# Semaphore waits that could evaluate to zero inside hardware loops: the x2 hand-over between VectorE and GpSimd, and a first expert pair taken out of the loop

A Trainium2 kernel in raw Bass, reviewed for correctness before it was run.

## The reference

~~~python
import numpy as np
import jax
import jax.numpy as jnp
def _softmax(x, axis=-1):
    return jax.nn.softmax(x, axis=axis)
def _gelu(x):
    return jax.nn.gelu(x, approximate=True)
def _silu(x):
    return jax.nn.silu(x)
def _sigmoid(x):
    return jax.nn.sigmoid(x)
def _layernorm(x, axis=-1, eps=1e-05):
    m = jnp.mean(x, axis=axis, keepdims=True)
    v = jnp.var(x, axis=axis, keepdims=True)
    return (x - m) / jnp.sqrt(v + eps)
def _scatter_add(tgt, idx, src, axis=0):
    return tgt.at[idx].add(src)
def _segment_sum(src, seg, n):
    return jax.ops.segment_sum(src, seg, n)
kernel_name = 'mk_decoder_postln_d1_seqx_r4_727fcc'
def setup_inputs(seed: int=0):
    np.random.seed(seed)
    _w = jnp.asarray
    def _rec_inputs():
        import jax
        import jax.numpy as jnp
        _rk = jax.random.key(seed)
        x = -0.0002928 + 1 * jax.random.normal(jax.random.fold_in(_rk, 1), (8, 256, 256), jnp.float32)
        _lenS = 256 - jax.random.randint(jax.random.fold_in(_rk, 7), (8,), 0, max(1, 256 // 4) + 1, jnp.int32)
        _lenS2 = 256 - jax.random.randint(jax.random.fold_in(_rk, 8), (8,), 0, max(1, 256 // 4) + 1, jnp.int32)
        _ctx_1024P = jax.random.normal(jax.random.fold_in(_rk, 11), (8, 16, 256), jnp.float32)
        _ctx_1024c = jax.random.dirichlet(jax.random.fold_in(_rk, 511), 0.3 * jnp.ones((16,), jnp.float32), (8, 256))
        _ctx_1024t = jnp.einsum('bsk,bkd->bsd', _ctx_1024c, _ctx_1024P)
        _ctx_1024t = _ctx_1024t * jax.lax.rsqrt(jnp.mean(jnp.square(_ctx_1024t)) + 1e-12) * 0.953939
        ctx_1024 = -1.39393e-06 + 0.999914 * (_ctx_1024t + 0.3 * jax.random.normal(jax.random.fold_in(_rk, 611), (8, 256, 256), jnp.float32))
        return (x, ctx_1024)
    x, ctx_1024 = _rec_inputs()
    def _L0_attn_setup():
        import jax, jax.numpy as jnp
        import numpy as np
        B, T, D = (2, 512, 256)
        H, W = (16, 64)
        HD = D // H
        key = jax.random.key(seed)
        ks = jax.random.split(key, 5)
        s = 0.02
        return {'x': jax.random.normal(ks[0], (B, T, D), dtype=jnp.float32), 'Wqkv': jax.random.normal(ks[1], (3 * D, D), dtype=jnp.float32) * s, 'bqkv': jax.random.normal(ks[2], (3 * D,), dtype=jnp.float32) * s, 'Wo': jax.random.normal(ks[3], (D, D), dtype=jnp.float32) * s, 'bo': jax.random.normal(ks[4], (D,), dtype=jnp.float32) * s}
    _L0_attn_all = _L0_attn_setup()
    _L0_attn_in = {k: v for k, v in _L0_attn_all.items() if k in ('Wqkv', 'bqkv', 'Wo', 'bo')}
    del _L0_attn_all
    def _L0_xattn_setup():
        import jax, jax.numpy as jnp
        import numpy as np
        NUM_HEADS = 16
        EMBED = 256
        ATTN = 256
        HEAD_DIM = ATTN // NUM_HEADS
        NEG = -2.0 ** 32 + 1.0
        LN_EPS = 1e-05
        def _layer_norm(x, gamma, beta):
            mu = jnp.mean(x, axis=-1, keepdims=True)
            var = jnp.mean(jnp.square(x - mu), axis=-1, keepdims=True)
            return (x - mu) * jax.lax.rsqrt(var + LN_EPS) * gamma + beta
        key = jax.random.key(seed)
        ks = jax.random.split(key, 12)
        B, S = (2, 512)
        scale_in = 1.0 / np.sqrt(EMBED)
        return {'query': jax.random.normal(ks[0], (B, S, EMBED), jnp.float32), 'key': jax.random.normal(ks[1], (B, S, EMBED), jnp.float32), 'value': jax.random.normal(ks[2], (B, S, EMBED), jnp.float32), 'Wq': jax.random.normal(ks[3], (EMBED, ATTN), jnp.float32) * scale_in, 'bq': jnp.zeros((ATTN,), jnp.float32), 'Wk': jax.random.normal(ks[4], (EMBED, ATTN), jnp.float32) * scale_in, 'bk': jnp.zeros((ATTN,), jnp.float32), 'Wv': jax.random.normal(ks[5], (EMBED, ATTN), jnp.float32) * scale_in, 'bv': jnp.zeros((ATTN,), jnp.float32), 'gamma': jnp.ones((ATTN,), jnp.float32), 'beta': jnp.zeros((ATTN,), jnp.float32)}
    _L0_xattn_all = _L0_xattn_setup()
    _L0_xattn_in = {k: v for k, v in _L0_xattn_all.items() if k in ('Wq', 'bq', 'Wk', 'bk', 'Wv', 'bv', 'gamma', 'beta')}
    del _L0_xattn_all
    def _L0_ffn_setup():
        import jax, jax.numpy as jnp
        import numpy as np
        NUM_GROUPS = 2
        EXPERT_CAPACITY = 160
        NUM_SELECTED = 2
        key = jax.random.key(seed)
        k1, k2, k3, k4 = jax.random.split(key, 4)
        B, S, H, E, F = (4, 512, 256, 8, 1024)
        return {'input_emb': jax.random.normal(k1, (B, S, H), dtype=jnp.float32), 'w_router': jax.random.normal(k2, (H, E), dtype=jnp.float32) * 0.02, 'wi': jax.random.normal(k3, (E, H, F), dtype=jnp.float32) * 0.02, 'wo': jax.random.normal(k4, (E, F, H), dtype=jnp.float32) * 0.02}
    _L0_ffn_all = _L0_ffn_setup()
    _L0_ffn_in = {k: v for k, v in _L0_ffn_all.items() if k in ('w_router', 'wi', 'wo')}
    del _L0_ffn_all
    return {'x': x, 'ctx_1024': ctx_1024, 'L0_attn_Wqkv': _L0_attn_in['Wqkv'], 'L0_attn_bqkv': _L0_attn_in['bqkv'], 'L0_attn_Wo': _L0_attn_in['Wo'], 'L0_attn_bo': _L0_attn_in['bo'], 'L0_xattn_Wq': _L0_xattn_in['Wq'], 'L0_xattn_bq': _L0_xattn_in['bq'], 'L0_xattn_Wk': _L0_xattn_in['Wk'], 'L0_xattn_bk': _L0_xattn_in['bk'], 'L0_xattn_Wv': _L0_xattn_in['Wv'], 'L0_xattn_bv': _L0_xattn_in['bv'], 'L0_xattn_gamma': _L0_xattn_in['gamma'], 'L0_xattn_beta': _L0_xattn_in['beta'], 'L0_ffn_w_router': _L0_ffn_in['w_router'], 'L0_ffn_wi': _L0_ffn_in['wi'], 'L0_ffn_wo': _L0_ffn_in['wo']}
def reference(x, ctx_1024, L0_attn_Wqkv, L0_attn_bqkv, L0_attn_Wo, L0_attn_bo, L0_xattn_Wq, L0_xattn_bq, L0_xattn_Wk, L0_xattn_bk, L0_xattn_Wv, L0_xattn_bv, L0_xattn_gamma, L0_xattn_beta, L0_ffn_w_router, L0_ffn_wi, L0_ffn_wo):
    import jax
    import jax.numpy as jnp
    def _L0_attn_ref(x, Wqkv, bqkv, Wo, bo):
        import jax, jax.numpy as jnp
        import numpy as np
        B, T, D = (2, 512, 256)
        H, W = (16, 64)
        HD = D // H
        b, t, d = x.shape
        qkv = x @ Wqkv.T + bqkv
        qkv = qkv.reshape(b, t, 3, H, HD)
        q = jnp.transpose(qkv[:, :, 0], (0, 2, 1, 3))
        k = jnp.transpose(qkv[:, :, 1], (0, 2, 1, 3))
        v = jnp.transpose(qkv[:, :, 2], (0, 2, 1, 3))
        scores = jnp.einsum('bhid,bhjd->bhij', q, k) / jnp.sqrt(jnp.float32(HD))
        i = jnp.arange(t)[:, None]
        j = jnp.arange(t)[None, :]
        mask = (j <= i) & (j >= i - (W - 1))
        scores = jnp.where(mask, scores, -jnp.inf)
        probs = jax.nn.softmax(scores, axis=-1)
        y = jnp.einsum('bhij,bhjd->bhid', probs, v)
        y = jnp.transpose(y, (0, 2, 1, 3)).reshape(b, t, d)
        return y @ Wo.T + bo
    def _L0_xattn_ref(query, key, value, Wq, bq, Wk, bk, Wv, bv, gamma, beta):
        import jax, jax.numpy as jnp
        import numpy as np
        NUM_HEADS = 16
        EMBED = 256
        ATTN = 256
        HEAD_DIM = ATTN // NUM_HEADS
        NEG = -2.0 ** 32 + 1.0
        LN_EPS = 1e-05
        def _layer_norm(x, gamma, beta):
            mu = jnp.mean(x, axis=-1, keepdims=True)
            var = jnp.mean(jnp.square(x - mu), axis=-1, keepdims=True)
            return (x - mu) * jax.lax.rsqrt(var + LN_EPS) * gamma + beta
        B, S, _ = query.shape
        H, D = (NUM_HEADS, HEAD_DIM)
        q = jax.nn.relu(query @ Wq + bq)
        k = jax.nn.relu(key @ Wk + bk)
        v = jax.nn.relu(value @ Wv + bv)
        qh = q.reshape(B, S, H, D)
        kh = k.reshape(B, S, H, D)
        vh = v.reshape(B, S, H, D)
        scores = jnp.einsum('bqhd,bkhd->bhqk', qh, kh) / jnp.sqrt(jnp.float32(D))
        causal = jnp.tril(jnp.ones((S, S), jnp.bool_))
        scores = jnp.where(causal[None, None], scores, jnp.float32(NEG))
        probs = jax.nn.softmax(scores, axis=-1)
        out = jnp.einsum('bhqk,bkhd->bqhd', probs, vh).reshape(B, S, H * D)
        out = out + q
        return _layer_norm(out, gamma, beta)
    def _L0_ffn_ref(input_emb, w_router, wi, wo):
        import jax, jax.numpy as jnp
        import numpy as np
        NUM_GROUPS = 2
        EXPERT_CAPACITY = 160
        NUM_SELECTED = 2
        B, S, H = input_emb.shape
        E = w_router.shape[1]
        G = NUM_GROUPS
        T = B * S // G
        C = EXPERT_CAPACITY
        K = NUM_SELECTED
        x = input_emb.reshape(G, T, H)
        router_logits = jnp.einsum('gth,he->gte', x.astype(jnp.float32), w_router.astype(jnp.float32))
        router_probs = jax.nn.softmax(router_logits, axis=-1)
        gate, idx = jax.lax.top_k(router_probs, K)
        mask = jax.nn.one_hot(idx, E, dtype=jnp.float32)
        mask_kt = jnp.swapaxes(mask, 1, 2).reshape(G, K * T, E)
        pos = jnp.cumsum(mask_kt, axis=1) * mask_kt - 1.0
        pos = jnp.swapaxes(pos.reshape(G, K, T, E), 1, 2)
        disp_k = jax.nn.one_hot(pos, C, dtype=jnp.float32) * mask[..., None]
        dispatch = disp_k.sum(axis=2)
        combine = jnp.einsum('gtk,gtkec->gtec', gate, disp_k)
        expert_in = jnp.einsum('gtec,gth->egch', dispatch, x)
        h = jax.nn.relu(jnp.einsum('egch,ehf->egcf', expert_in, wi))
        expert_out = jnp.einsum('egcf,efh->egch', h, wo)
        y = jnp.einsum('gtec,egch->gth', combine, expert_out)
        return y.reshape(B, S, H)
    x = _layernorm(x + _L0_attn_ref(x, L0_attn_Wqkv, L0_attn_bqkv, L0_attn_Wo, L0_attn_bo), axis=-1)
    x = _layernorm(x + _L0_xattn_ref(x, ctx_1024, ctx_1024, L0_xattn_Wq, L0_xattn_bq, L0_xattn_Wk, L0_xattn_bk, L0_xattn_Wv, L0_xattn_bv, L0_xattn_gamma, L0_xattn_beta), axis=-1)
    x = _layernorm(x + _L0_ffn_ref(x, L0_ffn_w_router, L0_ffn_wi, L0_ffn_wo), axis=-1)
    return x
_drawn_inputs = setup_inputs
def setup_inputs(seed=0):
    import zlib
    import numpy as np
    out = dict(_drawn_inputs(seed))
    spreads = {'L0_xattn_bq': (0.0, 0.1),
     'L0_xattn_bk': (0.0, 2.0),
     'L0_xattn_bv': (0.0, 0.1),
     'L0_xattn_gamma': (1.0, 0.2),
     'L0_xattn_beta': (0.0, 0.1)}
    factors = {'L0_attn_bqkv': 5.039}
    for name, (base, spread) in spreads.items():
        noise = np.random.default_rng([zlib.crc32(name.encode()), seed]).standard_normal(out[name].shape)
        drawn = base * np.exp(spread * noise) if base else spread * noise
        out[name] = jnp.asarray(drawn.astype(out[name].dtype))
    for name, factor in factors.items():
        out[name] = (out[name] * factor).astype(out[name].dtype)
    return out
~~~

## The kernel before

This version passed the check below.

Parts that the change does not touch are left out, as marked.

~~~python
from contextlib import ExitStack
import concourse.bass as bass
from concourse import mybir
F32 = mybir.dt.float32
BF16 = mybir.dt.bfloat16
U32 = mybir.dt.uint32
ALU = mybir.AluOpType
ACT = mybir.ActivationFunctionType
AX = mybir.AxisListType.X
P = 128
B, T, D = 8, 256, 256
H, HD, WIN = 16, 16, 64
C = D // P
STEP_B = 2
ST = STEP_B * T
STEPS = B // STEP_B
TT = ST // P
QT = T // P
NT = B * QT
G = H // 4
Q_SLOTS = (0, 1, 0, 1, 2, 0)
K_SLOTS = (0, 0, 1, 1, 0, 2)
KR = 6 * HD
MR = 3
KEYS0 = {"s": 192, "c": 256}
E, TOPK, CAP, F = 8, 2, 160, 1024
GROUPS = 2
GT = NT // GROUPS
SLOTS = GROUPS * CAP
FC = F // P
FULL = SLOTS // P
REST = SLOTS - FULL * P
BAD = 4096.0
NEG = -3.0e38
EPS = 1e-5
PROLOGUE = (
# ... lines 37 to 42 left out
LOOP = (
# ... lines 44 to 53 left out
EPILOGUE = (
# ... lines 55 to 60 left out
WORK_JOBS = {"SF": 8, "CK": 4, "CV": 2, "CQ": 4, "M": 1, "Y1s": 2, "Y1c": 3, "Y2": 1, "Y3": 1, "R": 2, "W": 9}
WB = 2
W_LOADS = 10
def jobs_of(seg):
    return WORK_JOBS[seg[0] + seg[1] if seg[0] == "Y1" else seg[0]]
XB = 6
PAIR_JOBS = [(kind, i, n) for i in range(2) for kind, count in (("h", FC), ("y", FULL + 1)) for n in range(count)]
PER_BANK = [len(PAIR_JOBS[b::XB]) for b in range(XB)]
# ... lines 69 to 74 left out
class WorkTurns:
# ... lines 76 to 89 left out
    def at(self, phase, seg, j):
# ... lines 91 to 96 left out
        return b, n
def wait(eng, sem, value):
    if not isinstance(value, int) or value > 0:
        eng.wait_ge(sem, value)
def attention_and_experts(nc: bass.Bass, a, out):
    turns = WorkTurns()
    with ExitStack() as ctx:
        def sb(name, shape, dt=F32):
            return ctx.enter_context(nc.sbuf_tensor(name, shape, dt))
        def sem(name):
            return ctx.enter_context(nc.semaphore(name))
        work = [ctx.enter_context(nc.psum_tensor(f"work{i}", [P, 512], F32)) for i in range(WB)]
        nat = [ctx.enter_context(nc.psum_tensor(f"nat{i}", [P, 512], F32)) for i in range(2)]
        byk = [ctx.enter_context(nc.psum_tensor(f"byk{i}", [P, 512], F32)) for i in range(2)]
        pv = ctx.enter_context(nc.psum_tensor("pv", [P, 512], F32))
        spare = ctx.enter_context(nc.psum_tensor("spare", [P, 512], F32))
# ... lines 113 to 127 left out
        wr = sb("wr", [P, C, 8])
        xres = sb("xres", [P, NT, D])
        xin = sb("xin", [P, TT, D])
        ctxin = sb("ctxin", [P, TT, D])
# ... lines 132 to 139 left out
        ARENA_U = H * ST // 2
# ... lines 141 to 158 left out
        newton = sb("newton", [P, QT])
        eps = sb("eps", [P, 1])
        x1 = sb("x1", [P, TT, D])
        x2 = sb("x2", [P, QT, D])
        x2T = sb("x2T", [P, C, T])
        logits = sb("logits", [P, NT, E])
# ... lines 165 to 167 left out
        NM = GROUPS * E * TOPK * GT
# ... lines 169 to 184 left out
        WI, WO, HT_, XE, XET = C * F, FC * D, FC * SLOTS, (FULL + 1) * D, C * SLOTS
# ... lines 186 to 192 left out
        YE = FULL * D + P
# ... lines 194 to 196 left out
        part_dram = {k: nc.dram_tensor(f"part_{k}", [D, 3, ST], BF16).ap() for k in ("sq", "sk", "cq", "ck")}
        m_dram = nc.dram_tensor("m_rows", [MR, H, T], BF16).ap()
        x_dram = nc.dram_tensor("expert_x", [E * SLOTS, D], F32).ap()
        y_dram = nc.dram_tensor("expert_y", [E * SLOTS + 1, D], F32).ap()
        cleared = sem("cleared"); zeros_ready = sem("zeros_ready"); routed = sem("routed")
        diff_ready = sem("diff_ready"); expd_ready = sem("expd_ready"); choice_ready = sem("choice_ready")
        counted = sem("counted"); put_done = sem("put_done"); got_sem = [sem(f"got{i}") for i in range(NT // QT)]
        wi_in = [sem(f"wi_in{i}") for i in range(2)]; wo_in = [sem(f"wo_in{i}") for i in range(2)]
        xe_in = [sem(f"xe_in{i}") for i in range(2)]
        ex_full = [sem(f"ex_full{i}") for i in range(XB + C)]
        ex_free = [sem(f"ex_free{i}") for i in range(XB + C)]
        y_stored = [sem(f"y_stored{i}") for i in range(2)]
        out_ready = sem("out_ready"); out_stored = [sem(f"out_stored{i}") for i in range(2)]
        w_in = sem("w_in"); w_in2 = sem("w_in2"); x_in = sem("x_in"); ctx_in = sem("ctx_in")
        consts = sem("consts"); ones_ready = sem("ones_ready");
        work_full = [sem(f"work_full{i}") for i in range(WB)]
        work_free = [sem(f"work_free{i}") for i in range(WB)]
        nat_full = [sem(f"nat_full{i}") for i in range(2)]
        nat_free = [sem(f"nat_free{i}") for i in range(2)]
        byk_full = [sem(f"byk_full{i}") for i in range(2)]
        pv_full = sem("pv_full")
        yT_ready = sem("yT_ready")
        xin_ready = sem("xin_ready"); xb_ready = sem("xb_ready")
        split = {"q": sem("split_q"), "k": sem("split_k")}
        stored = {"q": sem("stored_q"), "k": sem("stored_k")}
        stacked = {k: sem(f"stacked_{k}") for k in ("sq", "sk", "cq", "ck")}
        v_ready = sem("v_ready")
        mp_ready = sem("mp_ready")
        m_stored = sem("m_stored"); m_rows = sem("m_rows")
        exp_ready = sem("exp_ready")
        x1_ready = sem("x1_ready"); x2_ready = sem("x2_ready")
        x2_saved = sem("x2_saved")
        var_ready = sem("var_ready"); rstd_ready = sem("rstd_ready"); lnv_ready = sem("lnv_ready")
        dve_seq = sem("dve_seq"); pool_seq = sem("pool_seq")
        done = sem("done")
        def unit(step, layer, b):
            return step * 4 + (b if layer == "s" else 2 + b)
        def norms_before(step, layer, b):
            return step * 6 + (b if layer == "s" else 2 + 2 * b)
        def walk(handlers, fori):
            def run(plan, phase, s_step, c_step):
                for seg in plan:
                    f = handlers.get(seg[0])
                    if f is not None:
                        step = c_step if len(seg) > 1 and seg[1] == "c" else s_step
                        f(phase, seg, step, *seg[1:])
            run(PROLOGUE, ("pro", 0), 0, 0)
            with fori(0, STEPS - 1) as it:
                if "begin" in handlers:
                    handlers["begin"]()
                run(LOOP, ("loop", it), it + 1, it)
            if "begin" in handlers:
                handlers["begin"]()
            run(EPILOGUE, ("epi", 0), STEPS, STEPS - 1)
        def emptied(eng, phase, seg, *jobs):
            for j in jobs:
                b, n = turns.at(phase, seg, j)
                eng.wait_ge(work_free[b], n + 1)
        banks8 = [*work, *nat, *byk, pv, spare]
        def experts(eng, pair):
            with eng.Fori(0, E // 2 - 1) as it:
                pair(it, False)
            pair(E // 2 - 1, True)
        def ex_result(eng, job, it):
            b, n = expert_turn(job, it)
            eng.wait_ge(ex_free[b], n + 1)
        block = ctx.enter_context(nc.Block())
        @block.sync
        def _(sp):
            x_v = a["x"].rearrange("b (t p) d -> p (b t) d", p=P)
            sp.dma_start(xin[:, :, :], x_v[:, 0:TT, :]).then_inc(x_in, 16)
            wload = arena[:, 0:6 * D].rearrange("p (m d) -> p m d", m=6)
            sp.dma_start(wload, a["L0_attn_Wqkv"].rearrange("(m p) d -> p m d", p=P)).then_inc(w_in, 16)
            sp.dma_start(arena[:, 6 * D:8 * D].rearrange("p (m d) -> p m d", m=2),
                         a["L0_attn_Wo"].rearrange("(m p) d -> p m d", p=P)).then_inc(w_in, 16)
            sp.dma_start(bias_rows[0:2 * C, :], a["L0_attn_bqkv"][0:2 * D].rearrange("(m p) -> m p", p=P)).then_inc(w_in, 16)
            for n, b_in in enumerate("qk"):
                sp.dma_start(bias_rows[(2 + n) * C:(3 + n) * C, :], a[f"L0_xattn_b{b_in}"].rearrange("(m p) -> m p", p=P))\
                    .then_inc(w_in, 16)
            for dst, src in ((bv["s"], a["L0_attn_bqkv"][2 * D:3 * D]), (bv["c"], a["L0_xattn_bv"]), (bo, a["L0_attn_bo"]),
                             (gamma, a["L0_xattn_gamma"]), (beta, a["L0_xattn_beta"])):
                sp.dma_start(dst[:, :], src.partition_broadcast(P)).then_inc(w_in, 16)
            for i in range(1, STEPS):
                sp.dma_start(xres[:, i * TT:(i + 1) * TT, :], x_v[:, i * TT:(i + 1) * TT, :]).then_inc(x_in, 16)
            for n in "qkv":
                sp.dma_start(wc[n][:, :, :], a[f"L0_xattn_W{n}"].rearrange("(c p) n -> p c n", p=P)).then_inc(w_in2, 16)
            sp.dma_start(wr[:, :, :], a["L0_ffn_w_router"].rearrange("(c p) e -> p c e", p=P)).then_inc(w_in2, 16)
            sp.wait_ge(zeros_ready, 1)
            sp.dma_start(x_dram.rearrange("(n p) d -> p n d", p=P),
                         zeros[:, :].unsqueeze(1).broadcast_to([P, E * SLOTS // P, D])).then_inc(cleared, 16)
# ... lines 287 to 294 left out
            def stack_side(layer, side, step, waits):
# ... lines 296 to 299 left out
                sp.wait_ge(split[side], is_split)
                wait(sp, stacked[key], was_loaded)
                sp.dma_start(part_dram[key].rearrange("(c p) s t -> p c s t", p=P), parts[side][:, :, :, :])\
                    .then_inc(stored[side], 16)
                for s, v in waits:
                    wait(sp, s, v)
                sp.wait_ge(stored[side], is_stored)
                slots = Q_SLOTS if side == "q" else K_SLOTS
# ... lines 308 to 312 left out
            def SF(ph, seg, step):
                sp.dma_start(ctxin[:, :, :], ctx_v[:, bass.ds(step * TT, TT), :]).then_inc(ctx_in, 16)
                stack_side("s", "q", step, unit_used("s", step))
                if isinstance(step, int):
# ... lines 317 to 321 left out
            def M(ph, seg, step, layer, b):
                were_loaded, are_stored = held(unit(step, layer, b) * 16, unit(step, layer, b) * 16 + 16)
                emptied(sp, ph, seg, 0)
                wait(sp, m_rows, were_loaded)
                sp.dma_start(m_dram.rearrange("m h t -> (m h) t"), mT[:, :]).then_inc(m_stored, 16)
                sp.wait_ge(m_stored, are_stored)
                sp.dma_start(stack[layer + "q"][KR:KR + MR, :, b * T:(b + 1) * T], m_dram).then_inc(m_rows, 16)
            walk({"SF": SF, "CQ": CQ, "M": M}, sp.Fori)
            sp.wait_ge(pv_full, 2 * B * G)
            wi_v = a["L0_ffn_wi"].rearrange("e (c p) f -> p e c f", p=P)
            wo_v = a["L0_ffn_wo"].rearrange("e (c p) d -> p e c d", p=P)
            def load_weights(e, i):
                sp.dma_start(wi[i], wi_v[:, bass.ds(e, 1), :, :].rearrange("p e c f -> p (e c) f")).then_inc(wi_in[i], 16)
                sp.dma_start(wo[i], wo_v[:, bass.ds(e, 1), :, :].rearrange("p e c f -> p (e c) f")).then_inc(wo_in[i], 16)
            def load_tokens(e, i):
                sp.dma_start(xe[i][:, 0:FULL, :], x_dram[bass.ds(e * SLOTS, FULL * P), :].rearrange("(t p) d -> p t d", p=P))\
                    .then_inc(xe_in[i], 16)
                sp.dma_start(xe[i][0:REST, FULL, :], x_dram[bass.ds(e * SLOTS + FULL * P, REST), :]).then_inc(xe_in[i], 16)
            for i in range(2):
                load_weights(i, i)
            sp.wait_ge(put_done, NT * TOPK * 16)
            for i in range(2):
                load_tokens(i, i)
            def pair(it, last):
                for i in range(2):
                    e = it * 2 + i
                    for n in range(FULL + 1):
                        ex_result(sp, ("y", i, n), it)
                    sp.dma_start(y_dram[bass.ds(e * SLOTS, FULL * P), :].rearrange("(t p) d -> p t d", p=P),
                                 ye[i][:, 0:FULL * D].rearrange("p (t d) -> p t d", t=FULL)).then_inc(y_stored[i], 16)
                    for n in range(2):
                        sp.dma_start(y_dram[bass.ds(e * SLOTS + FULL * P, REST), n * P:(n + 1) * P],
                                     ye[i][n * REST:(n + 1) * REST, FULL * D:YE]).then_inc(y_stored[i], 16)
                    if not last:
                        load_weights(e + 2, i)
                        load_tokens(e + 2, i)
            experts(sp, pair)
            out_v = out.rearrange("b (t p) d -> p (b t) d", p=P)
            for n in range(NT // QT):
# ... lines 361 to 365 left out
        def _(pe):
            def work_job(phase, seg, j, emit):
                b, n = turns.at(phase, seg, j)
                wait(pe, work_free[b], n)
                emit(work[b]).then_inc(work_full[b], 1)
            def transposes(bank, srcs):
# ... lines 372 to 419 left out
            def CQ(ph, seg, step):
                pe.wait_ge(x1_ready, (step + 1) * STEP_B)
                chunks_in(ph, seg, x1)
                emptied(pe, ph, seg, 0, 1)
                for m in range(C):
                    work_job(ph, seg, C + m, lambda bank: by_feature(bank, wc["q"], m))
            def bank_scores(bank, full, mask, pairs):
                n = mask.shape[1] * mask.shape[2]
                nc.tensor.matmul(bank[:, 0:n], identb[:, :], mask[:, :, :].rearrange("p a b -> p (a b)"), start=True, stop=False)
                w = mask.shape[2]
                for i, (lhsT, rhs) in enumerate(pairs):
                    last = nc.tensor.matmul(bank[:, i * w:(i + 1) * w], lhsT, rhs, start=False, stop=(i == len(pairs) - 1))
                last.then_inc(full, 1)
            def N(ph, seg, step, layer, b, g):
# ... lines 434 to 437 left out
                U = unit(step, layer, b)
# ... lines 439 to 442 left out
                for i, (mask, heads, q0, k0) in enumerate(banks):
                    job = 3 * g + i
                    wait(pe, nat_free[job % 2], U * 6 + job // 2)
                    bank_scores(nat[job % 2], nat_full[job % 2], mask,
                                [(q[0:KR, h, q0:q0 + P], k[0:KR, h, k0:k0 + mask.shape[2]]) for h in heads])
# ... lines 448 to 455 left out
            def product_v(ph, step, U, layer, b, g):
# ... lines 457 to 459 left out
                elif g == 0:
                    pe.wait_ge(v_ready, (step + 1) * 2)
                wait(pe, yT_ready, U * G + g)
                for kt in range(QT):
                    for j in range(4):
# ... lines 465 to 470 left out
            def T_(ph, seg, step, layer, b, g):
                q, k = stack[layer + "q"], stack[layer + "k"]
                U = unit(step, layer, b)
# ... lines 474 to 480 left out
                for i, (mask, heads, k0, q0, w) in enumerate(banks):
                    job = 3 * g + i
                    wait(pe, exp_ready, U * (3 * G) + job - 1)
                    bank_scores(byk[job % 2], byk_full[job % 2], mask,
                                [(k[0:KR + MR, h, k0:k0 + P], q[0:KR + MR, h, q0:q0 + w]) for h in heads])
# ... lines 486 to 489 left out
            def Y1(ph, seg, step, layer, b):
                U = unit(step, layer, b)
# ... lines 492 to 510 left out
            def R(ph, seg, step, layer, b):
                pe.wait_ge(x2_ready, step * STEP_B + b + 1)
                work_job(ph, seg, 0, lambda bank: transposes(
                    bank, [x2[:, t, c * P:(c + 1) * P] for c in range(C) for t in range(QT)]))
                emptied(pe, ph, seg, 0)
                def router(bank):
# ... lines 517 to 522 left out
            pe.wait_ge(consts, 2)
            walk({"SF": SF, "CK": CK, "CV": CV, "CQ": CQ, "N": N, "M": M, "T": T_, "Y1": Y1, "Y2": Y2, "Y3": Y3, "R": R}, pe.Fori)
            pe.wait_ge(choice_ready, 1)
            pe.wait_ge(consts, 2)
            nc.tensor.matmul(spare[:, 0:NM], tri[:, :], choice[:, :], start=True, stop=True)
            nc.tensor.matmul(spare[:, NM:2 * NM], onesb[:, :], choice[:, :], start=False, stop=True, skip_group_check=True)\
                .then_inc(counted, 1)
            emptied(pe, ("epi", 0), ("R", "c", 1), 0, 1)
# ... lines 531 to 533 left out
            def ex_job(job, it, emit):
                b, n = expert_turn(job, it)
                wait(pe, ex_free[b], n)
                emit(banks8[b]).then_inc(ex_full[b], 1)
            def tokens_T(i, it):
# ... lines 539 to 555 left out
            def output(i, it):
# ... lines 557 to 573 left out
                ex_job(("y", i, FULL), it, rest)
            def pair(it, last):
                for i in range(2):
                    for c in range(C):
# ... lines 578 to 582 left out
            tokens_T(0, 0)
            experts(pe, pair)
        @block.scalar
        def _(act):
# ... lines 587 to 607 left out
            def SF(ph, seg, step):
                xT_out(ph, seg)
                if isinstance(step, int):
                    emptied(act, ph, ("W",), 8)
                    act.wait_ge(consts, 2)
                wait(act, stored["q"], q_step(step, "s") * 16)
                for m in range(C):
                    f_out(ph, seg, C + m, fq["s"][:, m, :], parts["q"][:, m, 0, :], ACT.Identity, bias[:, 0, m:m + 1], 0.25)
                wait(act, stored["k"], q_step(step, "s") * 16)
                for m in range(C):
                    f_out(ph, seg, 2 * C + m, fk[:, m, :], parts["k"][:, m, 0, :], ACT.Identity, bias[:, 0, C + m:C + m + 1], 1.0)
# ... lines 619 to 628 left out
            def M(ph, seg, step, layer, b):
                U = unit(step, layer, b)
                wait(act, m_stored, U * 16)
                take(ph, seg, 0, lambda bank: nc.scalar.activation(mT[:, :], bank[0:MR * H, :].bitcast(BF16)[:, 0:T], ACT.Copy))
            def yT_out(U, g):
                act.wait_ge(pv_full, U * G + g + 1)
                nc.scalar.activation(yT[:, g, :], pv[:, 0:T], ACT.Copy).then_inc(yT_ready, 1)
            def T_(ph, seg, step, layer, b, g):
                U = unit(step, layer, b)
                n0 = KEYS0[layer]
                wait(act, pv_full, U * G + g - 1)
                for i in range(3):
                    job = 3 * g + i
# ... lines 642 to 651 left out
            def rstd_of(number):
                act.wait_ge(var_ready, number + 1)
                nc.scalar.activation(lnv[:, :], mv[:, :, 1], ACT.Ln, bias=eps[:, :]).then_inc(lnv_ready, 1)
                act.wait_ge(lnv_ready, number + 1)
                nc.scalar.activation(rstd[:, :], lnv[:, :], ACT.Exp, scale=-0.5).then_inc(rstd_ready, 1)
# ... lines 657 to 664 left out
            def R(ph, seg, step, layer, b):
                copy_out(ph, seg, 0, x2T[:, :, :])
            walk({"SF": SF, "CK": CK, "CQ": CQ, "M": M, "T": T_, "Y1": Y1, "Y2": Y2, "Y3": Y3, "R": R}, act.Fori)
            act.wait_ge(diff_ready, 1)
            nc.scalar.activation(expd[:, :, :], diff[:, :, :], ACT.Exp).then_inc(expd_ready, 1)
# ... lines 670 to 673 left out
            def tokens_T(i, it):
                if i == 0 and isinstance(it, int) and it == 0:
                    act.wait_ge(routed, 1)
                for c in range(C):
                    ex_take(("x", i, c), it, lambda bank: nc.scalar.activation(xeT[i][:, c, :], bank[:, 0:SLOTS], ACT.Copy))
            def pair(it, last):
                for i in range(2):
                    for f in range(0, FC, 2):
                        ex_take(("h", i, f), it, lambda bank: nc.scalar.activation(hT[i][:, f, :], bank[:, 0:SLOTS], ACT.Relu))
                    if not (last and i == 1):
                        tokens_T(1 - i, it + i)
                    wait(act, y_stored[i], it * 48)
                    ex_take(("y", i, 1), it, lambda bank: nc.scalar.activation(ye[i][:, D:2 * D], bank[:, 0:D], ACT.Copy))
            tokens_T(0, 0)
            experts(act, pair)
            for n in range(NT // QT):
                rstd_of(6 * STEPS + n)
        @block.vector
        def _(dve):
            V = nc.vector
# ... lines 694 to 701 left out
            def split23(dst, f, rest, last_sem, before):
                wait(dve, last_sem, before)
                link(V.tensor_tensor(rest, f, dst[0], ALU.subtract))
                link(V.tensor_copy(dst[1], rest))
# ... lines 706 to 717 left out
            def v_out(ph, seg, j0, layer, step):
                wait(dve, pv_full, (unit(step, layer, 1) - 4 + 1) * G)
                for n in range(2):
                    b, cnt = turns.at(ph, seg, j0 + n)
# ... lines 722 to 738 left out
            def N(ph, seg, step, layer, b, g):
                U = unit(step, layer, b)
# ... lines 741 to 751 left out
                if g == G - 1:
                    for n in range(2):
                        dve.wait_ge(nat_free[n], (U + 1) * 6)
                    wait(dve, m_stored, U * 16)
                    link(V.tensor_copy(mp[:, :, 0:H], negm[:, :, :]))
                    split23([mp[:, :, i * H:(i + 1) * H] for i in range(3)], negm[:, :, :], rm[:, :, :], mp_ready, U)
            def norm(number, dst_of, last):
# ... lines 759 to 763 left out
                i.then_inc(var_ready, 1)
                dve.wait_ge(rstd_ready, number + 1)
                link(V.tensor_tensor(newton[:, :], rstd[:, :], rstd[:, :], ALU.mult))
                link(V.scalar_tensor_tensor(out=newton[:, :], in0=mv[:, :, 1], scalar=EPS, in1=newton[:, :], op0=ALU.add, op1=ALU.mult))
                link(V.tensor_scalar(newton[:, :], newton[:, :], -0.5, 1.5, ALU.mult, ALU.add))
                link(V.tensor_tensor(rstd[:, :], rstd[:, :], newton[:, :], ALU.mult))
                for t in range(QT):
                    i = V.tensor_scalar(dst_of(t), r[:, t, :], mv[:, t, 0:1], rstd[:, t:t + 1], ALU.subtract, ALU.mult)
                last(i)
            def Y1(ph, seg, step, layer, b):
                for t in range(QT):
                    bk, n = turns.at(ph, seg, t)
                    dve.wait_ge(work_full[bk], n + 1)
                    y = work[bk][:, :].rearrange("p (h d) -> p h d", h=H)
                    link(V.reciprocal(rec[:, t, :], y[:, :, HD]))
                    V.tensor_tensor(ynat[:, t, :].rearrange("p (h d) -> p h d", h=H), y[:, :, 0:HD],
                                        rec[:, t, :].unsqueeze(2).broadcast_to([P, H, HD]), ALU.mult).then_inc(work_free[bk], 1)
                emptied(dve, ph, seg, 0, 1)
                if layer == "s":
                    return
                bk, n = turns.at(ph, seg, QT)
                dve.wait_ge(work_full[bk], n + 1)
                V.scalar_tensor_tensor(out=r[:, :, :], in0=work[bk][:, :].rearrange("p (t d) -> p t d", t=QT), scalar=4.0,
                                       in1=ynat[:, :, :], op0=ALU.mult, op1=ALU.add).then_inc(work_free[bk], 1)
                emptied(dve, ph, seg, QT)
                norm(norms_before(step, layer, b), lambda t: r[:, t, :], link)
                link(V.tensor_tensor(r[:, :, :], r[:, :, :], gamma[:, :].unsqueeze(1).broadcast_to([P, QT, D]), ALU.mult))
                link(V.tensor_tensor(r[:, :, :], r[:, :, :], beta[:, :].unsqueeze(1).broadcast_to([P, QT, D]), ALU.add))
                link(V.tensor_tensor(r[:, :, :], r[:, :, :], x1[:, b * QT:(b + 1) * QT, :], ALU.add))
                wait(dve, x2_saved, step * STEP_B + b)
                norm(norms_before(step, layer, b) + 1, lambda t: x2[:, t, :], lambda i: i.then_inc(x2_ready, 1))
            def Y3(ph, seg, step, layer, b):
                bk, n = turns.at(ph, seg, 0)
                dve.wait_ge(work_full[bk], n + 1)
                dve.wait_ge(xb_ready, step + 1)
                V.tensor_tensor(r[:, :, :], work[bk][:, :].rearrange("p (t d) -> p t d", t=QT), xb[:, b * QT:(b + 1) * QT, :],
                                ALU.add).then_inc(work_free[bk], 1)
                emptied(dve, ph, seg, 0)
                norm(norms_before(step, layer, b), lambda t: x1[:, b * QT + t, :], lambda i: i.then_inc(x1_ready, 1))
            def R(ph, seg, step, layer, b):
                bk, n = turns.at(ph, seg, 1)
                dve.wait_ge(work_full[bk], n + 1)
                V.tensor_copy(logits[:, bass.ds((step * STEP_B + b) * QT, QT), :],
                              work[bk][:, 0:QT * 8].rearrange("p (t e) -> p t e", t=QT)).then_inc(work_free[bk], 1)
            walk({"begin": begin, "SF": SF, "CV": CV, "CQ": CQ, "N": N, "Y1": Y1, "Y3": Y3, "R": R}, dve.Fori)
            emptied(dve, ("epi", 0), ("R", "c", 1), 1)
            for t in range(NT):
                i = V.max(top[:, t, :], logits[:, t, :])
            link(i)
            V.tensor_tensor(diff[:, :, :], top[:, :, :], top[:, :, 0:1].broadcast_to([P, NT, 8]), ALU.subtract).then_inc(diff_ready, 1)
            for t in range(NT):
                i = V.max_index(topi[:, t, :], top[:, t, :], logits[:, t, :])
            link(i)
            link(V.tensor_copy(idxf[:, :, :], topi[:, :, 0:TOPK]))
            dve.wait_ge(consts, 2)
            by_choice = choice[:, :].rearrange("p (g e k t) -> p g t e k", g=GROUPS, e=E, k=TOPK)
            for g in range(GROUPS):
                for k in range(TOPK):
                    i = V.tensor_tensor(by_choice[:, g, :, :, k], iota_e[:, :].unsqueeze(1).broadcast_to([P, GT, E]),
# ... lines 823 to 848 left out
            def ex_take(job, it, emit):
                b, n = expert_turn(job, it)
                dve.wait_ge(ex_full[b], n + 1)
                emit(banks8[b]).then_inc(ex_free[b], 1)
            def pair(it, last):
                for i in range(2):
                    for f in range(1, FC, 2):
                        ex_take(("h", i, f), it, lambda bank: V.tensor_scalar(hT[i][:, f, :], bank[:, 0:SLOTS], 0.0, None, ALU.max))
                    wait(dve, y_stored[i], it * 48)
                    ex_take(("y", i, 0), it, lambda bank: V.tensor_copy(ye[i][:, 0:D], bank[:, 0:D]))
                    ex_take(("y", i, FULL), it, lambda bank: V.tensor_copy(ye[i][:, FULL * D:YE], bank[:, 0:P]))
            experts(dve, pair)
            for n in range(NT // QT):
                dve.wait_ge(got_sem[n], QT * TOPK * 16)
                wait(dve, out_ready, n)
                for k in range(TOPK):
                    for t in range(QT):
                        tile = n * QT + t
                        i = V.scalar_tensor_tensor(out=r[:, t, :], in0=got[:, tile * TOPK + k, :], scalar=gates[:, tile, k:k + 1],
                                                   in1=xres[:, tile, :] if k == 0 else r[:, t, :], op0=ALU.mult, op1=ALU.add)
                    link(i)
                wait(dve, out_stored[n % 2], n // 2 * 16)
                norm(6 * STEPS + n, lambda t: xin[:, (n % 2) * QT + t, :], lambda i: i.then_inc(out_ready, 1))
        @block.gpsimd
        def _(pool):
            g_ = nc.gpsimd
            seq = [0]
            def link(ins):
                seq[0] += 1
                ins.then_inc(pool_seq, 1)
                pool.wait_ge(pool_seq, seq[0])
            def begin():
                seq[0] = 0
                pool.sem_clear(pool_seq)
            g_.memset(ident[:, :], 0.0)
            link(g_.memset(identb[:, :], 0.0))
            g_.affine_select(out=identb[:, :], in_=identb[:, :], compare_op=ALU.not_equal, fill=1.0, base=0,
                             pattern=[[-1, P]], channel_multiplier=1)
            g_.affine_select(out=ident[:, :], in_=ident[:, :], compare_op=ALU.not_equal, fill=1.0, base=0,
                             pattern=[[-1, P]], channel_multiplier=1).then_inc(consts, 1)
            g_.memset(eps[:, :], EPS)
            g_.memset(mp[:, :, :], 0.0)
            for layer in "sc":
                g_.memset(vone[layer][:, :, :, :], 1.0)
            masks = [mq0["s"], mq0["c"], mq1["s"], mq1["c"], mk0["s"], mk0["c"], mk1["s"], mk1["c"]]
            for m in masks:
                last = g_.memset(m[:, :, :], 0.0)
            link(last)
            def keep(m, base, cm, step):
                return g_.affine_select(out=m[:, :, :], in_=m[:, :, :], compare_op=ALU.is_ge, fill=NEG, base=base,
                                        pattern=[[0, m.shape[1]], [step, m.shape[2]]], channel_multiplier=cm)
            keep(mq0["s"], 0, 1, -1)
            keep(mq0["c"], 0, 1, -1)
            keep(mq1["s"], P - WIN, 1, -1)
            keep(mq1["c"], P, 1, -1)
            keep(mk0["s"], 0, -1, 1)
            keep(mk0["c"], 0, -1, 1)
            keep(mk1["s"], 0, -1, 1)
            link(keep(mk1["c"], 0, -1, 1))
            keep(mq0["s"], WIN - 1, -1, 1)
            keep(mq1["s"], -1, -1, 1)
            keep(mk0["s"], WIN - 1, 1, -1)
            link(keep(mk1["s"], WIN - 1, 1, -1))
            g_.memset(zeros[:, :], 0.0)
            g_.memset(onesb[:, :], 1.0)
            g_.memset(tri[:, :], 1.0)
            g_.memset(goes_on[:, :], 1.0)
            for g in range(GROUPS):
                g_.memset(gbase[:, g, :], float(g * CAP - 1))
            link(g_.iota(iota_e[:, :], [[1, E]], base=0, channel_multiplier=0, allow_small_or_imprecise_dtypes=True))
            g_.memset(goes_on[:, :].rearrange("p (a b) -> p a b", b=TOPK * GT)[:, :, 0:1], 0.0).then_inc(zeros_ready, 1)
            pool.wait_ge(zeros_ready, 1)
            g_.affine_select(out=tri[:, :], in_=tri[:, :], compare_op=ALU.is_ge, fill=0.0, base=0,
                             pattern=[[1, P]], channel_multiplier=-1).then_inc(consts, 1)
            pool.wait_ge(consts, 2)
            def k_split(ph, seg, j0, n_before):
                for m in range(C):
                    emptied(pool, ph, seg, j0 + m)
                    p = [parts["k"][:, m, i, :] for i in range(3)]
                    wait(pool, split["k"], n_before * C + m)
                    link(g_.tensor_tensor(resk[:, :], fk[:, m, :], p[0], ALU.subtract))
                    link(g_.tensor_copy(p[1], resk[:, :]))
                    g_.tensor_tensor(p[2], resk[:, :], p[1], ALU.subtract).then_inc(split["k"], 1)
            def SF(ph, seg, step):
                if isinstance(step, int):
                    pool.wait_ge(x_in, 16 * STEPS)
                else:
                    g_.tensor_copy(xin[:, :, :], xres[:, bass.ds(step * TT, TT), :]).then_inc(xin_ready, 1)
                    pool.wait_ge(xin_ready, step)
                    pool.wait_ge(x1_ready, step * STEP_B)
                if isinstance(step, int):
                    pool.wait_ge(w_in, 16 * W_LOADS)
                g_.tensor_tensor(xb[:, :, :], xin[:, :, :], bo[:, :].unsqueeze(1).broadcast_to([P, TT, D]), ALU.add)\
                    .then_inc(xb_ready, 1)
                k_split(ph, seg, 2 * C, step * 2)
                if isinstance(step, int):
                    emptied(pool, ph, ("W",), 6, 7)
                    pool.wait_ge(split["k"], C)
                    link(g_.memset(stack["sk"][KR:KR + MR, :, :], 1.0))
                    g_.memset(stack["ck"][KR:KR + MR, :, :], 1.0).then_inc(ones_ready, 1)
                    pool.wait_ge(ones_ready, 1)
            def CQ(ph, seg, step):
                k_split(ph, ("CK",), C, step * 2 + 1)
            def R(ph, seg, step, layer, b):
                n = step * STEP_B + b
                pool.wait_ge(x2_ready, n + 1)
                g_.tensor_copy(xres[:, bass.ds(n * QT, QT), :], x2[:, :, :]).then_inc(x2_saved, 1)
            walk({"begin": begin, "SF": SF, "CQ": CQ, "R": R}, pool.Fori)
            pool.wait_ge(routed, 1)
            pool.wait_ge(cleared, 32)
            pool.wait_ge(x2_saved, B)
            for tile in range(NT):
                for k in range(TOPK):
                    col = (tile // GT) * (TOPK * GT) + k * GT + tile % GT
                    pool.indirect_dma_start(out=x_dram, out_offset=bass.IndirectOffsetOnAxis(ap=put[:, col:col + 1], axis=0),
                                            in_=xres[:, tile, :], in_offset=None, bounds_check=E * SLOTS - 1, oob_is_err=False)\
                        .then_inc(put_done, 16)
            for i in range(2):
                pool.wait_ge(y_stored[i], (E // 2) * 48)
            for tile in range(NT):
                for k in range(TOPK):
                    col = (tile // GT) * (TOPK * GT) + k * GT + tile % GT
                    pool.indirect_dma_start(out=got[:, tile * TOPK + k, :], out_offset=None, in_=y_dram,
                                            in_offset=bass.IndirectOffsetOnAxis(ap=get[:, col:col + 1], axis=0))\
                        .then_inc(got_sem[tile // QT], 16)
_INS = ["x", "ctx_1024", "L0_attn_Wqkv", "L0_attn_bqkv", "L0_attn_Wo", "L0_attn_bo", "L0_xattn_Wq", "L0_xattn_bq",
        "L0_xattn_Wk", "L0_xattn_bk", "L0_xattn_Wv", "L0_xattn_bv", "L0_xattn_gamma", "L0_xattn_beta",
        "L0_ffn_w_router", "L0_ffn_wi", "L0_ffn_wo"]
def kernel(**inputs):
    import numpy as np
    import concourse.bacc as bacc
    from concourse.bass_utils import run_bass_kernel_spmd
    nc = bacc.Bacc("TRN2", target_bir_lowering=False, num_devices=1)
    arrays, a = {}, {}
    for name in _INS:
        array = np.ascontiguousarray(inputs[name])
        arrays[f"in_{name}"] = array
        a[name] = nc.dram_tensor(f"in_{name}", array.shape, mybir.dt.from_np(array.dtype), kind="ExternalInput").ap()
    out = nc.dram_tensor("out", [B, T, D], F32, kind="ExternalOutput").ap()
    attention_and_experts(nc, a, out)
# ... lines 989 to 991 left out
~~~

## The change

The kernel runs a post-norm decoder layer and a two-choice mixture of experts in raw Bass, with semaphore targets computed from the loop counter. Some targets were zero on a loop's first trip and so asked for nothing. The x2 hand-over now starts with one credit, given by the `eps` memset under the new name `x2_free`, so every wait on it asks for at least one. The expert loop emits pair 0 in Python, where `wait` drops zero targets, loops over pairs 1 and 2, and still emits the last pair separately.

~~~diff
--- before.py
+++ after.py
@@ -224,9 +224,9 @@
         mp_ready = sem("mp_ready")
         m_stored = sem("m_stored"); m_rows = sem("m_rows")
         exp_ready = sem("exp_ready")
         x1_ready = sem("x1_ready"); x2_ready = sem("x2_ready")
-        x2_saved = sem("x2_saved")
+        x2_free = sem("x2_free")
         var_ready = sem("var_ready"); rstd_ready = sem("rstd_ready"); lnv_ready = sem("lnv_ready")
         dve_seq = sem("dve_seq"); pool_seq = sem("pool_seq")
         done = sem("done")
         def unit(step, layer, b):
@@ -253,9 +253,10 @@
                 b, n = turns.at(phase, seg, j)
                 eng.wait_ge(work_free[b], n + 1)
         banks8 = [*work, *nat, *byk, pv, spare]
         def experts(eng, pair):
-            with eng.Fori(0, E // 2 - 1) as it:
+            pair(0, False)
+            with eng.Fori(1, E // 2 - 1) as it:
                 pair(it, False)
             pair(E // 2 - 1, True)
         def ex_result(eng, job, it):
             b, n = expert_turn(job, it)
@@ -789,9 +790,9 @@
                 norm(norms_before(step, layer, b), lambda t: r[:, t, :], link)
                 link(V.tensor_tensor(r[:, :, :], r[:, :, :], gamma[:, :].unsqueeze(1).broadcast_to([P, QT, D]), ALU.mult))
                 link(V.tensor_tensor(r[:, :, :], r[:, :, :], beta[:, :].unsqueeze(1).broadcast_to([P, QT, D]), ALU.add))
                 link(V.tensor_tensor(r[:, :, :], r[:, :, :], x1[:, b * QT:(b + 1) * QT, :], ALU.add))
-                wait(dve, x2_saved, step * STEP_B + b)
+                dve.wait_ge(x2_free, step * STEP_B + b + 1)
                 norm(norms_before(step, layer, b) + 1, lambda t: x2[:, t, :], lambda i: i.then_inc(x2_ready, 1))
             def Y3(ph, seg, step, layer, b):
                 bk, n = turns.at(ph, seg, 0)
                 dve.wait_ge(work_full[bk], n + 1)
@@ -885,9 +886,9 @@
             g_.affine_select(out=identb[:, :], in_=identb[:, :], compare_op=ALU.not_equal, fill=1.0, base=0,
                              pattern=[[-1, P]], channel_multiplier=1)
             g_.affine_select(out=ident[:, :], in_=ident[:, :], compare_op=ALU.not_equal, fill=1.0, base=0,
                              pattern=[[-1, P]], channel_multiplier=1).then_inc(consts, 1)
-            g_.memset(eps[:, :], EPS)
+            g_.memset(eps[:, :], EPS).then_inc(x2_free, 1)
             g_.memset(mp[:, :, :], 0.0)
             for layer in "sc":
                 g_.memset(vone[layer][:, :, :, :], 1.0)
             masks = [mq0["s"], mq0["c"], mq1["s"], mq1["c"], mk0["s"], mk0["c"], mk1["s"], mk1["c"]]
@@ -951,13 +952,13 @@
                 k_split(ph, ("CK",), C, step * 2 + 1)
             def R(ph, seg, step, layer, b):
                 n = step * STEP_B + b
                 pool.wait_ge(x2_ready, n + 1)
-                g_.tensor_copy(xres[:, bass.ds(n * QT, QT), :], x2[:, :, :]).then_inc(x2_saved, 1)
+                g_.tensor_copy(xres[:, bass.ds(n * QT, QT), :], x2[:, :, :]).then_inc(x2_free, 1)
             walk({"begin": begin, "SF": SF, "CQ": CQ, "R": R}, pool.Fori)
             pool.wait_ge(routed, 1)
             pool.wait_ge(cleared, 32)
-            pool.wait_ge(x2_saved, B)
+            pool.wait_ge(x2_free, B + 1)
             for tile in range(NT):
                 for k in range(TOPK):
                     col = (tile // GT) * (TOPK * GT) + k * GT + tile % GT
                     pool.indirect_dma_start(out=x_dram, out_offset=bass.IndirectOffsetOnAxis(ap=put[:, col:col + 1], axis=0),
~~~

## The check

The check is the build for the chip, then a run in the instruction-level simulator with its race detector on. The run must end, and the outputs must be finite and agree with the reference within bounds. The ways it can end:

A. it passes
B. a data race: two accesses to the same memory (SBUF, PSUM or DRAM) that nothing orders, a PSUM bank conflict among them
C. a semaphore race: a wait that different increments can meet, or an increment or clear that is not ordered with a wait and can change what the wait sees
D. deadlock or hang: instructions wait on each other for ever, whether the build finds the cycle, the simulator stops, or the run times out
E. NaN or inf turns up in an output or on the way
F. wrong values: finite, but they differ from the reference by more than the check allows
G. a read of memory that was never written or still holds another tile's data, or an access out of bounds
H. the build refuses the kernel: no space, an operand or instruction that the hardware rules do not allow, or a check of the builder such as low-precision accumulation
I. the chip stops the program with an error

## The review, before the run

**The x2 credit.** VectorE writes `x2` in `Y1`, and GpSimd copies it to `xres` in `R`. The old wait for item n was `x2_saved >= n`. The new one is `dve.wait_ge(x2_free, step * STEP_B + b + 1)`, with one extra increment from `g_.memset(eps[:, :], EPS).then_inc(x2_free, 1)`.
- For n = 0 the wait needs 1, which is the memset.
- For n = 7 it needs 8, which is the memset plus copies 0 to 6.
- Copy n cannot stand in for the memset. It sits behind `pool.wait_ge(x2_ready, n + 1)`, and `x2_ready` reaches n + 1 only after VectorE has passed its own wait for item n. Exactly one set of increments can meet each wait.
- The memset is issued once, before `walk`. `begin` clears only `pool_seq` on GpSimd, so the credit survives the loop.
- The final `pool.wait_ge(x2_free, B + 1)` needs 9. The supply is 1 plus 8 copies (three loop trips of two and two in the epilogue). No increment is missing or spare.
- The memset carried no increment before and carries one now. It sits ahead of the same `link(last)` and `consts` steps, so ScalarE's reads of `eps` are ordered as before.

**Old name.** `x2_saved` appeared in the declaration, in `Y1`, in GpSimd's `R` and in the final wait. All four are renamed. A use in a hidden line would stop the build, but hidden lines are said not to be touched.

**Peeled expert loop.** E // 2 is 4. The old order was `Fori(0, 3)` giving 0, 1, 2, then `pair(3, True)`. The new order is 0, then `Fori(1, 3)` giving 1, 2, then 3. The end is exclusive, as `walk` already relies on. SyncE, TensorE, ScalarE and VectorE all go through `experts`, so all four peel alike.

**Counts across the peel.**
- `ex_full` and `ex_free`: targets come from `expert_turn(job, it)`, and the tail already calls it with an integer. `PAIR_JOBS` has 22 entries over 6 banks, so 4 or 3 turns per bank per pair, unchanged.
- `y_stored[i]`: three DMAs of 16 make 48 per expert. `wait(act, y_stored[i], it * 48)` is skipped at 0, then asks 48, 96 and 144. GpSimd's total of `(E // 2) * 48` = 192 still holds.
- Weights and tokens: pair 0 loads experts 2 and 3, pair 1 loads 4 and 5, pair 2 loads 6 and 7, and the last loads none. These follow `ex_result` on the output jobs, as before, so the buffers are not overwritten early.
- `bass.ds` with integers: `load_weights(i, i)` and `load_tokens(i, i)` already do this, and the last pair does it for `y_dram`.

**Branches on an integer `it`.** Peeling makes `it` a Python integer where it was a register.
- ScalarE's `tokens_T` tests `i == 0 and isinstance(it, int) and it == 0`. Pair 0 calls `tokens_T(1, 0)` and `tokens_T(0, 1)`; neither matches. The `routed` wait is still emitted once, by the call before `experts`.
- TensorE's `tokens_T` and `output` are partly hidden. A similar test there is the least certain place. An extra wait would most likely be on something already reached before the first `tokens_T(0, 0)`, and the sequence of jobs is otherwise the old one.

**Other risks.** VectorE and GpSimd `link` counters are not used inside `pair`, so a peeled body cannot shift `dve_seq`. No PSUM bank, matmul flag, dtype or shape changes, and arithmetic is identical. Code grows by one pair, and no SBUF is added. The semaphore count is unchanged.

The place that deserves the least trust is the hidden TensorE code under an integer `it`, followed by `Fori` with a start other than 0.

Chances: A 93%, B 1%, C 2%, D 1%, E 0.3%, F 1%, G 0.7%, H 1%, I 0%.
Forecast: A.

## The result

The version passed the check.

## Which parts matter

Each of these was run through the same check:

- the change without its part at lines 889 to 889 (from `g_.memset(eps[:, :], EPS)`) of the kernel before: deadlocked ("DeadlockException: Deadlock detected! / simulate(): machine quiescent with 27 timeline(s) still parked — deadlock: /   core 0 I-1308: parked on DeviceAcquire { device: Engine { engine: PE, component: WAIT_STAGE }, role: OTHER, parts: DeviceParts { mask: 65535, mode: 0 } }")

## Why

**The x2 hand-over.** In VectorE's `Y1`, the wait `dve.wait_ge(x2_free, step * STEP_B + b + 1)` comes before the `norm` whose last instruction raises `x2_ready`. In GpSimd's `R`, `pool.wait_ge(x2_ready, n + 1)` comes before the copy that raises `x2_free`. So for item 0 VectorE needs `x2_free` at 1, and copy 0 needs VectorE to have passed that wait. Only an increment from outside this ring can start it. That is `g_.memset(eps[:, :], EPS).then_inc(x2_free, 1)`, issued before `walk`.

The run with that line left as it was decides this point: it deadlocked, with "27 timeline(s) still parked". The one entry printed is parked on the PE engine's WAIT_STAGE and names no semaphore. TensorE's `R` also waits for `x2_ready`, so a parked TensorE fits, but placing the root at VectorE's first wait comes from the code.

**Counts.** Items run from 0 to 7. VectorE asks for n + 1, which is the credit and copies 0 to n - 1. Copy n cannot stand in for a missing earlier one, because it needs VectorE past wait n. In the first version the wait asked for n with no credit, so the requirement on the copies is unchanged. `begin` on GpSimd clears only `pool_seq`, so the credit survives into the loop.

**The final GpSimd wait.** `pool.wait_ge(x2_free, B + 1)` asks for 9, and 1 + 8 are supplied. Had it stayed at `B`, the credit and seven copies would have met it. The indirect DMAs could then have read `xres` while copy 7 was unfinished. That slip was not run.

**The peeled expert loop.** `E // 2` is 4. `pair(0, False)`, `Fori(1, 3)` and `pair(3, True)` give pairs 0, 1, 2 and 3. The exclusive end matches `walk`, where the loop over `STEPS - 1` is followed by an epilogue at `STEPS - 1`. SyncE, TensorE, ScalarE and VectorE all go through `experts`, so they stay in step. A loop still starting at 0 would have repeated pair 0 with targets already met (not run).

**`y_stored`.** Three DMAs of 16 give 48 per expert. In pair 0, `wait(act, y_stored[i], it * 48)` is now dropped; later pairs ask for 48, 96 and 144. Stores of the next pair on one semaphore follow result copies that have waited for all 48, so increments of two pairs do not mix. GpSimd's total stays 4 × 48 = 192.

**Integer `it` in pair 0.** ScalarE's test needs `i == 0` and `it == 0`. Pair 0 calls `tokens_T(1, 0)` and then `tokens_T(0, 1)`, so ScalarE emits no second wait for `routed`.

**What is not settled.** The first version passed with zero targets on the first trip, so no run shows that either change was needed. No run leaves out the peel or the `+ 1` at the final wait. The TensorE expert code and the segment plans are partly left out; for those the pass itself is the evidence.

## On a chip

No chip run is shown. `rstd` comes from `Ln` and `Exp` on ScalarE, which the Trainium skill's "ScalarE: Activation LUTs" describes as spline tables with a measured error of up to 165 ULP for exp; the code follows them with one Newton step. That the semaphore counts hold on the chip rests on the code and the simulator's pass.

## The review in hindsight

The forecast of A was right. The deciding step was the count on `x2_free`: "For n = 0 the wait needs 1, which is the memset", joined with the argument that copy n sits behind `x2_ready` at n + 1. Together these say that the credit is the only thing able to start the ring, and the run without it deadlocked. The review did not say outright that removing the credit would deadlock, though its two sentences imply it.

There is one real gap. The review lists VectorE as the writer of `x2` and GpSimd as its reader, but TensorE's `R` also reads it, in `transposes(bank, [x2[:, t, c * P:(c + 1) * P] ...])`. `x2_free` does not count that read. The old wait did not count it either, so the change does not affect it. VectorE's own `R`, which waits for the router job that TensorE issues after the transposes, would order it if that segment precedes the next `Y1`. A full list of readers should have included it.

The peel was checked with the right numbers: pairs 0 to 3, 48 per expert, and the two `tokens_T` calls of pair 0. The TensorE code named as least trusted lies in lines left out above; neither it nor the `Fori` that starts at 1 gave trouble.

## What to carry to other kernels

When waits on a semaphore are raised by one so that none asks for zero, find the credit that meets the first wait and check that it comes from outside the waiter-holder ring. Here the kernel without that credit deadlocked. Then add one to every other target on the same semaphore, the final total included, and check that no clear removes the credit. List every reader of the buffer, since a free count says nothing of a reader that is not ordered before one of its increments.
